# A change to a kernel

A Trainium2 kernel in Tile. Each change is traced through the code before it is run; then its result is given, and at the end why.

## The inputs

The reference program's inputs, by name, type and shape:

~~~text
L0_attn_u: float32 [8, 512, 256]
L0_attn_in_proj_w: float32 [1552, 256]
L0_attn_conv_w: float32 [1024, 1, 4]
L0_attn_conv_b: float32 [1024]
L0_attn_dt_bias: float32 [8]
L0_attn_A_log: float32 [8]
L0_attn_D: float32 [8]
L0_attn_fc_D_w: float32 [8, 512]
L0_attn_norm_w: float32 [512]
L0_attn_out_proj_w: float32 [256, 512]
L0_ffn_Wr: float32 [256, 8]
L0_ffn_br: float32 [8]
L0_ffn_W1: float32 [8, 256, 1024]
L0_ffn_b1: float32 [8, 1024]
L0_ffn_W2: float32 [8, 1024, 256]
L0_ffn_b2: float32 [8, 256]
L1_attn_Wq: float32 [256, 256]
L1_attn_Wk: float32 [256, 256]
L1_attn_Wv: float32 [256, 256]
L1_attn_Wo: float32 [256, 256]
L1_attn_W_down_kv: float32 [256, 64]
L1_attn_W_up_k: float32 [64, 256]
L1_attn_W_up_v: float32 [64, 256]
L1_ffn_router_w: float32 [8, 256]
L1_ffn_router_b: float32 [8]
L1_ffn_experts_inter: float32 [7, 256, 1024]
L1_ffn_experts_out: float32 [7, 1024, 256]
~~~

## The kernel

This version passes the check below. Parts that the changes do not touch are left out, as marked.

~~~python
from contextlib import ExitStack
import concourse.bass as bass
import concourse.tile as tile
from concourse import mybir
from concourse._compat import with_exitstack
from concourse.masks import make_identity
FP = mybir.dt.float32
I32 = mybir.dt.int32
AF = mybir.ActivationFunctionType
ALU = mybir.AluOpType
AX = mybir.AxisListType
PSUM = bass.MemoryType.PSUM
DRAM = bass.MemoryType.DRAM
P = 128
B, S, DM = 8, 512, 256
NT = B * S
NTILE = NT // P
TPB = S // P
KC = DM // P
EPS = 1e-5
DI, NH, HD, DS = 512, 8, 64, 128
HC = DI // P
NXBC = 8
NE, FF = 8, 1024
FC = FF // P
NBLK = (NT + NE * (P - 1)) // P
CAP = NT // NE
NE1 = NE - 1
NSLOT1 = NE1 * CAP
HALF = CAP // 2
AH, AD, DL = 16, 16, 64
VW = AH * (AD + 1) + 16
CLAMP = 10000.0
DECAY = 0.01 * 0.01
def bc(ap, axis, shape):
    return ap.unsqueeze(axis).to_broadcast(shape)
@with_exitstack
def tile_kernel(ctx: ExitStack, tc: tile.TileContext, t, out: bass.AP):
    nc = tc.nc
    V, A, G, T, Y = nc.vector, nc.scalar, nc.gpsimd, nc.tensor, nc.sync
    const = ctx.enter_context(tc.tile_pool(name="const", bufs=1))
    res = ctx.enter_context(tc.tile_pool(name="res", bufs=1))
    dram = ctx.enter_context(tc.tile_pool(name="dram", bufs=1, space=DRAM))
    def ctile(name, shape, dtype=FP, pool=None):
        return (pool or const).tile(shape, dtype, name=name, tag=name)
    def load(name, shape, pool=None):
        w = ctile("w_" + name, shape, pool=pool)
        Y.dma_start(out=w, in_=t[name])
        return w
    ident = ctile("ident", [P, P])
    make_identity(nc, ident)
    ones = ctile("ones", [P, P])
    G.memset(ones, 1.0)
    def triangle(name, op, cm, step):
        m = ctile(name, [P, P])
        G.affine_select(out=m, in_=ones, pattern=[[step, P]], compare_op=op, fill=0.0, base=0, channel_multiplier=cm)
        return m
# ... lines 58 to 62 left out
    G.iota(pidx, pattern=[[0, 1]], base=0, channel_multiplier=1, allow_small_or_imprecise_dtypes=True)
    iota_e = ctile("iota_e", [P, NE])
    G.iota(iota_e, pattern=[[1, NE]], base=-NE, channel_multiplier=0, allow_small_or_imprecise_dtypes=True)
    iota_t = ctile("iota_t", [P, NTILE])
    G.iota(iota_t, pattern=[[P, NTILE]], base=0, channel_multiplier=0, allow_small_or_imprecise_dtypes=True)
    iota_b = ctile("iota_b", [P, NBLK])
    G.iota(iota_b, pattern=[[1, NBLK]], base=0, channel_multiplier=0, allow_small_or_imprecise_dtypes=True)
    zero = ctile("zero", [P, DM])
    G.memset(zero, 0.0)
    x_sb = res.tile([P, NTILE, DM], FP, name="x_sb", tag="x_sb")
    xnT = res.tile([P, KC, NT], FP, name="xnT", tag="xnT")
    xd0 = dram.tile([NBLK * P, DM], FP, name="xd0", tag="xd0")
    yd0 = dram.tile([NBLK * P, DM], FP, name="yd0", tag="yd0")
    xd1 = dram.tile([NSLOT1, DM], FP, name="xd1", tag="xd1")
    yd1 = dram.tile([NSLOT1 + 1, DM], FP, name="yd1", tag="yd1")
    for b in range(B):
# ... lines 79 to 81 left out
        )
    def clear(dst, rows):
        n = rows // P
        A.dma_start(out=dst.rearrange("(p r) d -> p r d", p=P), in_=bc(zero, 1, [P, n, DM]))
    clear(xd0, NBLK * P)
    clear(xd1, NSLOT1)
    A.dma_start(out=yd1[NSLOT1 : NSLOT1 + 1, :], in_=zero[0:1, :])
    def norm_and_project(xn, w_proj, n_proj, proj, pool, psum):
        for b in range(B):
            mv = pool.tile([P, TPB, 2], FP, name="mv", tag="mv")
            for c in range(TPB):
                st = pool.tile([P, 6], FP, name="st", tag="st", bufs=4)
                V.bn_stats(st, x_sb[:, b * TPB + c, :])
                V.bn_aggr(mv[:, c, :], st)
            ve = pool.tile([P, TPB], FP, name="ve", tag="ve")
# ... lines 97 to 103 left out
            for k in range(KC):
                tp = psum.tile([P, S], FP, name="tp", tag="tp", bufs=3)
# ... lines 106 to 108 left out
            pp = psum.tile([P, TPB, n_proj], FP, name="pp", tag="pp", bufs=2)
# ... lines 110 to 116 left out
    def rsqrt(pool, v, shape):
        sq = pool.tile(shape, FP, name="rq_s", tag="rq_s")
        A.activation(sq, v, AF.Sqrt)
        r = pool.tile(shape, FP, name="rq_r", tag="rq_r")
        V.reciprocal(r, sq)
        h = pool.tile(shape, FP, name="rq_h", tag="rq_h")
        V.tensor_tensor(h, r, r, ALU.mult)
        V.tensor_tensor(h, h, v, ALU.mult)
        V.tensor_scalar(h, h, -0.5, 1.5, ALU.mult, ALU.add)
        V.tensor_tensor(r, r, h, ALU.mult)
        return r
    E3 = [P, NTILE, NE]
    def softmax_experts(pool, logits, bias):
        pr = pool.tile(E3, FP, name="pr", tag="pr")
        V.tensor_tensor(pr, logits, bc(bias, 1, E3), ALU.add)
        m = pool.tile([P, NTILE], FP, name="sm_m", tag="sm_m")
        V.tensor_reduce(m, pr, AX.X, ALU.max)
        V.tensor_tensor(pr, pr, bc(m, 2, E3), ALU.subtract)
        A.activation(pr, pr, AF.Exp)
        V.tensor_reduce(m, pr, AX.X, ALU.add)
        V.reciprocal(m, m)
        V.tensor_tensor(pr, pr, bc(m, 2, E3), ALU.mult)
        return pr
    def first_max(pool, pr, tag):
        m = pool.tile([P, NTILE], FP, name="fm_m" + tag, tag="fm_m" + tag)
        V.tensor_reduce(m, pr, AX.X, ALU.max)
        oh = pool.tile(E3, FP, name="fm_o" + tag, tag="fm_o" + tag)
        V.tensor_tensor(oh, pr, bc(m, 2, E3), ALU.is_equal)
        V.tensor_tensor(oh, oh, bc(iota_e, 1, E3), ALU.mult)
        i = pool.tile([P, NTILE], FP, name="fm_i" + tag, tag="fm_i" + tag)
        V.tensor_reduce(i, oh, AX.X, ALU.min)
        V.tensor_tensor(oh, bc(i, 2, E3), bc(iota_e, 1, E3), ALU.is_equal)
        return m, oh
    def ranks(pool, psum, mask):
        flat = mask.rearrange("p t e -> p (t e)")
        pre = psum.tile([P, NTILE * NE], FP, name="pre", tag="pp", bufs=2)
        T.matmul(pre, row_lt, flat, start=True, stop=True)
        tot = psum.tile([P, NTILE * NE], FP, name="tot", tag="pp", bufs=2)
        T.matmul(tot, ones, flat, start=True, stop=True)
        total = pool.tile(E3, FP, name="rk_t", tag="rk_t")
# ... lines 157 to 159 left out
        while sh < NTILE:
            nxt = pool.tile(E3, FP, name="rk_c", tag="rk_c", bufs=2)
# ... lines 162 to 165 left out
        rank = pool.tile(E3, FP, name="rk_r", tag="rk_r")
        V.tensor_tensor(rank, cum, total, ALU.subtract)
        V.tensor_tensor(rank, rank, pre.rearrange("p (t e) -> p t e", e=NE), ALU.add)
        n = pool.tile([P, NE], FP, name="rk_n", tag="rk_n")
        V.tensor_copy(n, cum[:, NTILE - 1, :])
        return rank, n
    def slots_of(pool, oh, where, tag):
        pick = pool.tile(E3, FP, name="so_p", tag="so_p")
        V.tensor_tensor(pick, oh, where, ALU.mult)
        s = pool.tile([P, NTILE], FP, name="so_s" + tag, tag="so_s" + tag)
        V.tensor_reduce(s, pick, AX.X, ALU.add)
        return s
    l0 = ctx.enter_context(ExitStack())
    l0c = l0.enter_context(tc.tile_pool(name="l0c", bufs=1))
# ... lines 180 to 194 left out
    sel = l0c.tile([NH, HC, P], FP, name="sel", tag="sel")
# ... lines 196 to 204 left out
    dt = l0c.tile(D3, FP, name="dt", tag="dt")
    da = l0c.tile(D3, FP, name="da", tag="da")
    gate = l0c.tile([P, NTILE], FP, name="gate", tag="gate")
    slot0 = l0c.tile([P, NTILE], I32, name="slot0", tag="slot0")
    w_idx = l0c.tile([P, NBLK], I32, name="w_idx", tag="w_idx")
    blk_oh = l0c.tile([NE, NBLK], FP, name="blk_oh", tag="blk_oh")
    xs = ctx.enter_context(ExitStack())
    xn = xs.enter_context(tc.tile_pool(name="x0", bufs=1, side="right")).tile(
        [P, NTILE, DM], FP, name="xn0", tag="xn0"
    )
    with tc.tile_pool(name="r0", bufs=2) as pool, tc.tile_pool(name="r0b", bufs=1) as big, tc.tile_pool(
        name="r0p", bufs=2, space=PSUM
    ) as psum:
        proj = big.tile([P, NTILE, 2 * NH + NE], FP, name="proj0", tag="proj0")
# ... lines 219 to 223 left out
        over = big.tile([P, NE, NTILE], FP, name="over", tag="over")
        V.tensor_tensor(over, bc(n, 2, [P, NE, NTILE]), bc(iota_t, 1, [P, NE, NTILE]), ALU.is_gt)
        nb = big.tile([P, NE], FP, name="nb", tag="nb")
        V.tensor_reduce(nb, over, AX.X, ALU.add)
        end = big.tile([P, NE], FP, name="end", tag="end")
# ... lines 229 to 231 left out
        first = big.tile([P, NE], FP, name="first", tag="first")
# ... lines 233 to 237 left out
        past = big.tile(B3, FP, name="past", tag="past")
        V.tensor_tensor(past, bc(end[:, : NE - 1], 1, B3), bc(iota_b, 2, B3), ALU.is_le)
        be = big.tile([P, NBLK], FP, name="be", tag="be")
# ... lines 241 to 249 left out
        v = big.tile(D3, FP, name="sp_v", tag="sp_v")
        V.tensor_tensor(v, proj[:, :, : 2 * NH], bc(dt_bias, 1, D3), ALU.add)
        u = big.tile(D3, FP, name="sp_u", tag="sp_u")
        A.activation(u, v, AF.Abs)
        A.activation(u, u, AF.Exp, scale=-1.0)
        z = big.tile(D3, FP, name="sp_z", tag="sp_z")
# ... lines 256 to 258 left out
        z2 = big.tile(D3, FP, name="sp_z2", tag="sp_z2")
# ... lines 260 to 269 left out
        ea = big.tile([P, 2 * NH], FP, name="ea", tag="ea")
# ... lines 271 to 273 left out
    with tc.tile_pool(name="m1", bufs=1) as p1, tc.tile_pool(name="m2", bufs=2) as p2, tc.tile_pool(
        name="mp", bufs=1, space=PSUM
    ) as psum, ExitStack() as es:
        def bank(name, shape):
            return psum.tile(shape, FP, name=name, tag="bank", bufs=4)
        def banks(name, shape):
            return psum.tile(shape, FP, name=name, tag="banks", bufs=2)
        def expert_block(j):
            xd = e2.tile([P, DM], FP, name="xd", tag="xd")
            Y.dma_start(out=xd, in_=xd0[j * P : (j + 1) * P, :])
            gat = dict(in_offset=bass.IndirectOffsetOnAxis(ap=w_idx[:, j : j + 1], axis=0), out_offset=None)
            w1 = e2.tile([P, KC * FF], FP, name="w1", tag="w1")
            G.indirect_dma_start(out=w1, in_=t["w1"], bounds_check=NE * P - 1, oob_is_err=False, **gat)
            w2 = e1.tile([P, FC * DM], FP, name="w2", tag="w2")
            G.indirect_dma_start(out=w2, in_=t["w2"], bounds_check=NE * P - 1, oob_is_err=False, **gat)
            b1 = e2.tile([P, FC], FP, name="b1", tag="b1")
            G.indirect_dma_start(out=b1, in_=t["b1"], bounds_check=NE * P - 1, oob_is_err=False, **gat)
            ohb = e2.tile([NE, P], FP, name="ohb", tag="ohb")
# ... lines 292 to 295 left out
            xdT = e2.tile([P, DM], FP, name="xdT", tag="xdT")
            A.copy(xdT, tp)
            hp = banks("h_ps", [P, FC, P])
            hT = e1.tile([P, FC, P], FP, name="hT", tag="hT")
# ... lines 300 to 314 left out
            yo = e2.tile([P, DM], FP, name="yo", tag="yo")
            A.copy(yo, yp)
            Y.dma_start(out=yd0[j * P : (j + 1) * P, :], in_=yo)
        def scan_chunk(c, d, b, xc, x_tok, b_tok, st, yT, step):
# ... lines 319 to 325 left out
            HP = [P, NH, HD]
            au = p1.tile(H3, FP, name="au", tag="au")
# ... lines 328 to 334 left out
            mt = p2.tile(H3, FP, name="mt", tag="mt")
# ... lines 336 to 338 left out
            cbm = p2.tile([P, P], FP, name="cbm", tag="cbm")
            V.tensor_tensor(cbm, cb, msk, ALU.mult)
            V.tensor_tensor(mt, mt, bc(cbm, 1, H3), ALU.mult)
            xdt = p2.tile([P, DI], FP, name="xdt", tag="xdt")
# ... lines 343 to 357 left out
            if not first:
                ar = p1.tile([P, NH, HD], FP, name="ar", tag="ar")
# ... lines 360 to 366 left out
                ex = p2.tile([P, HC, P], FP, name="ex", tag="ex")
# ... lines 368 to 373 left out
            if not last:
# ... lines 375 to 377 left out
                dec = p2.tile([P, 2, NH], FP, name="dec", tag="dec")
                A.activation(dec, dp, AF.Exp)
                xdd = p1.tile([P, DI], FP, name="xdd", tag="xdd")
# ... lines 381 to 392 left out
        def state_space(b):
            toks = slice(b * S, (b + 1) * S)
            zs = p1.tile([P, HC, S], FP, name="zs", tag="zs")
            xc = p1.tile([P, NXBC, S], FP, name="xc", tag="xc")
            for o in range(HC + NXBC):
# ... lines 398 to 406 left out
                cv = p2.tile([P, S], FP, name="cv", tag="cv")
# ... lines 408 to 413 left out
            x_tok = p1.tile([P, TPB, DI], FP, name="x_tok", tag="x_tok")
            b_tok = p1.tile([P, TPB, 2, P], FP, name="b_tok", tag="b_tok")
# ... lines 416 to 425 left out
            yT = p1.tile([P, HC, S], FP, name="yT", tag="yT")
# ... lines 427 to 429 left out
            fd = p1.tile([NH, S], FP, name="fd", tag="fd")
# ... lines 431 to 439 left out
            st = [p1.tile([P, DI], FP, name=f"st{d}", tag=f"st{d}") for d in range(2)]
# ... lines 441 to 452 left out
            ms = p2.tile([P, TPB], FP, name="ms", tag="ms")
# ... lines 454 to 461 left out
        done = 0
        for b in range(B):
            state_space(b)
            if b == 0:
                xs.close()
                e1 = es.enter_context(tc.tile_pool(name="e1", bufs=1, side="right"))
                e2 = es.enter_context(tc.tile_pool(name="e2", bufs=2, side="right"))
# ... lines 469 to 474 left out
            for i in range(NTILE - TPB if b == B - 1 else 0, NTILE if b == B - 1 else NTILE - TPB):
                yg = e2.tile([P, DM], FP, name="yg", tag="xd")
# ... lines 477 to 484 left out
    l1c = ctx.enter_context(tc.tile_pool(name="l1c", bufs=1))
    w_r = load("w_r", [P, KC, NE], l1c)
    rb = load("rb", [P, NE], l1c)
# ... lines 488 to 493 left out
    Y.dma_start(out=hv[:DL, :, :AD], in_=t["w_uv"])
    G.memset(hv[DL : DL + 1, :, AD : AD + 1], 1.0)
    NBAND = 2 * S - P
    band = l1c.tile([P, NBAND], FP, name="band", tag="band")
    G.iota(band, pattern=[[1, NBAND]], base=P - S, channel_multiplier=-1, allow_small_or_imprecise_dtypes=True)
    A.activation(band, band, AF.Abs)
    A.activation(band, band, AF.Exp, scale=-DECAY)
    slot1 = [l1c.tile([P, NTILE], I32, name=f"slot1{k}", tag=f"slot1{k}") for k in range(2)]
    wsel = [l1c.tile([P, NTILE], FP, name=f"wsel{k}", tag=f"wsel{k}") for k in range(2)]
    xn = xs.enter_context(tc.tile_pool(name="x1", bufs=1, side="right")).tile(
        [P, NTILE, DM], FP, name="xn1", tag="xn1"
    )
    with tc.tile_pool(name="r1", bufs=2) as pool, tc.tile_pool(name="r1b", bufs=1) as big, tc.tile_pool(
        name="r1p", bufs=2, space=PSUM
    ) as psum:
        proj = big.tile([P, NTILE, NE], FP, name="proj1", tag="proj1")
# ... lines 510 to 512 left out
        rest = big.tile(E3, FP, name="rest", tag="rest")
# ... lines 514 to 516 left out
        mask = big.tile(E3, FP, name="mask", tag="mask")
        for m, oh in ((m1, oh1), (m2, oh2)):
            pos = big.tile([P, NTILE], FP, name="pos", tag="pos")
# ... lines 520 to 522 left out
        rank, _ = ranks(big, psum, mask)
        noop = big.tile([P, NTILE], FP, name="noop", tag="noop")
        V.tensor_tensor(noop, pr[:, :, NE1], mask[:, :, NE1], ALU.mult)
        valid = big.tile(E3, FP, name="valid", tag="valid")
        V.tensor_scalar(valid, rank, float(CAP), None, ALU.is_lt)
        G.memset(valid[:, :, NE1 : NE1 + 1], 0.0)
        base = big.tile([P, NE], FP, name="base", tag="base")
        V.tensor_scalar(base, iota_e, float(CAP), float(NE * CAP - NSLOT1), ALU.mult, ALU.add)
        V.tensor_tensor(rank, rank, bc(base, 1, E3), ALU.add)
        for k, (m, oh) in enumerate(((m1, oh1), (m2, oh2))):
            V.tensor_tensor(oh, oh, valid, ALU.mult)
            sl = slots_of(big, oh, rank, "k")
            V.tensor_scalar(sl, sl, float(NSLOT1), None, ALU.add)
            V.tensor_copy(slot1[k], sl)
            V.tensor_copy(wsel[k], slots_of(big, oh, pr, "w"))
        for i in range(NTILE):
            xi = x_sb[:, i, :]
            V.scalar_tensor_tensor(xi, xn[:, i, :], noop[:, i : i + 1], xi, ALU.mult, ALU.add)
            for k in range(2):
                G.indirect_dma_start(
                    out=xd1, out_offset=bass.IndirectOffsetOnAxis(ap=slot1[k][:, i : i + 1], axis=0),
                    in_=xn[:, i, :], in_offset=None, bounds_check=NSLOT1 - 1, oob_is_err=False,
                )
    with tc.tile_pool(name="a1", bufs=1) as p1, tc.tile_pool(name="a2", bufs=2) as p2, tc.tile_pool(
        name="ap", bufs=1, space=PSUM
    ) as psum, ExitStack() as es:
        def bank(name, shape):
            return psum.tile(shape, FP, name=name, tag="bank", bufs=1)
        w_kv = p1.tile([P, KC, DL], FP, name="w_kv", tag="w_kv")
        w_kt = p2.tile([P, KC, DM], FP, name="w_kt", tag="qT", bufs=6)
        Y.dma_start(out=w_kt, in_=t["w_kt"])
        w_vt = p2.tile([P, KC, DM], FP, name="w_vt", tag="kT", bufs=6)
        Y.dma_start(out=w_vt, in_=t["w_vt"])
        w_dn = p1.tile([P, KC, DL], FP, name="w_dn", tag="w_dn")
        Y.dma_start(out=w_dn, in_=t["w_dn"])
        V.tensor_tensor(w_kt, w_kt, w_vt, ALU.add)
        for k in range(KC):
            wp = bank("wp", [P, DL])
            for o in range(KC):
                T.matmul(wp, w_kt[:, o, k * P : (k + 1) * P], w_dn[:, o, :], start=(o == 0), stop=(o == KC - 1))
            V.tensor_copy(w_kv[:, k, :], wp)
        def expert(e):
            w1 = e1.tile([P, KC, FF], FP, name="e_w1", tag="e_w1")
            Y.dma_start(out=w1, in_=t["ei"][e])
            w2 = e1.tile([P, FC, DM], FP, name="e_w2", tag="e_w2")
            Y.dma_start(out=w2, in_=t["eo"][e])
            for half in range(2):
                at = slice(e * CAP + half * HALF, e * CAP + (half + 1) * HALF)
                xd = e2.tile([P, 2, DM], FP, name="e_xd", tag="e_rows")
                Y.dma_start(out=xd, in_=xd1[at, :].rearrange("(c p) d -> p c d", p=P))
                xdT = e1.tile([P, KC, HALF], FP, name="e_xdT", tag="e_xdT")
                tp = bank("e_tp", [P, KC, HALF])
                for k in range(KC):
                    for c in range(2):
                        T.transpose(tp[:, k, c * P : (c + 1) * P], xd[:, c, k * P : (k + 1) * P], ident)
                A.copy(xdT, tp)
                yield
                hT = e1.tile([P, FC, HALF], FP, name="e_hT", tag="e_hT")
                for f in range(FC):
                    hp = bank("e_hp", [P, HALF])
                    for k in range(KC):
                        T.matmul(hp, w1[:, k, f * P : (f + 1) * P], xdT[:, k, :], start=(k == 0), stop=(k == KC - 1))
                    A.activation(hT[:, f, :], hp, AF.Relu)
                    yield
                yo = e2.tile([P, 2, DM], FP, name="e_yo", tag="e_rows")
                for c in range(2):
                    yp = bank("e_yp", [P, DM])
                    for f in range(FC):
                        T.matmul(yp, hT[:, f, c * P : (c + 1) * P], w2[:, f, :], start=(f == 0), stop=(f == FC - 1))
                        if f % 2 == 1 and f < FC - 1:
                            yield
                    A.copy(yo[:, c, :], yp)
                    yield
                Y.dma_start(out=yd1[at, :].rearrange("(c p) d -> p c d", p=P), in_=yo)
        def project(b, got):
            toks = slice(b * S, (b + 1) * S)
            lp = bank("lp", [DL, S])
            for k in range(KC):
                T.matmul(lp, w_kv[:, k, :], xnT[:, k, toks], start=(k == 0), stop=(k == KC - 1))
            lat = p1.tile([DL + 1, S], FP, name="lat", tag="lat")
            G.memset(lat[DL : DL + 1, :], 1.0)
            A.copy(lat[:DL, :], lp)
            yield
            for n in ("q", "k"):
                flat = p1.tile([P, KC, S], FP, name=n + "c", tag="qkc")
                for o in range(KC):
                    ps = bank(n + "p", [P, S])
                    if n == "q":
                        for k in range(KC):
                            T.matmul(
                                ps, w_q[:, k, o * P : (o + 1) * P], xnT[:, k, toks],
                                start=(k == 0), stop=(k == KC - 1),
                            )
                        A.mul(flat[:, o, :], ps, 1.0 / 16.0)
                    else:
                        T.matmul(ps, w_uk[:, o * P : (o + 1) * P], lat[:DL, :], start=True, stop=True)
                        A.copy(flat[:, o, :], ps)
                    yield
                rows = dram.tile([DM, S], FP, name=n + "d", tag=n + "d", bufs=2)
                Y.dma_start(out=rows.rearrange("(o p) s -> p o s", p=P), in_=flat)
                for g in range(4):
                    wide = p2.tile([P, S], FP, name=n + "T", tag=n + "T", bufs=6)
                    for i in range(4):
                        h = 4 * g + i
                        Y.dma_start(out=wide[32 * i : 32 * i + AD, :], in_=rows[h * AD : (h + 1) * AD, :])
                    got.append(wide)
            vt = p2.tile([P, TPB, VW], FP, name="vt", tag="vt")
            for c in range(TPB):
                vp = bank("vp", [P, VW])
                T.matmul(vp, lat[:, c * P : (c + 1) * P], w_uv, start=True, stop=True)
                A.copy(vt[:, c, :], vp)
                yield
            got.append(vt)
        def finish(b, oT):
            for c in range(TPB):
                fp = bank("fin", [P, DM])
                for j in range(KC):
                    T.matmul(fp, oT[:, j, c * P : (c + 1) * P], w_o[:, j, :], start=(j == 0), stop=(j == KC - 1))
                xi = x_sb[:, b * TPB + c, :]
                V.tensor_tensor(xi, xi, fp, ALU.add)
                yield
            finished.add(b)
            if b in combined:
                send(b)
        def send(b):
            for i in range(b * TPB, (b + 1) * TPB):
                Y.dma_start(out=out[i * P : (i + 1) * P, :], in_=x_sb[:, i, :])
        def combine(b):
            for i in range(b * TPB, (b + 1) * TPB):
                xi = x_sb[:, i, :]
                for k in range(2):
                    yg = e2.tile([P, DM], FP, name="yg1", tag="yg1")
                    G.indirect_dma_start(
                        out=yg, out_offset=None, in_=yd1,
                        in_offset=bass.IndirectOffsetOnAxis(ap=slot1[k][:, i : i + 1], axis=0),
                        bounds_check=NSLOT1, oob_is_err=False,
                    )
                    V.scalar_tensor_tensor(xi, yg, wsel[k][:, i : i + 1], xi, ALU.mult, ALU.add)
                yield
            combined.add(b)
            if b in finished:
                send(b)
        class Step:
            def __init__(self, b, g, c, inputs):
                self.b, self.g, self.c = b, g, c
                self.q, self.k, self.v = inputs[g], inputs[4 + g], inputs[8]
            def scores(self):
                cols = slice(self.c * P, (self.c + 1) * P)
                self.sp = [psum.tile([P, S], FP, name="s_ps", tag="s_ps", bufs=4) for _ in range(4)]
                for i in range(4):
                    r = slice(32 * i, 32 * i + AD)
                    T.matmul(self.sp[i], self.q[r, cols], self.k[r, :], start=True, stop=True)
            def softmax(self):
                at = S - P - self.c * P
                self.p = []
                for i in range(4):
                    s1 = p2.tile([P, S], FP, name="s1", tag="s1", bufs=8)
                    V.tensor_scalar(s1, self.sp[i], -CLAMP, CLAMP, ALU.max, ALU.min)
                    mx = p2.tile([P, 1], FP, name="mx", tag="mx", bufs=4)
                    V.tensor_tensor_reduce(
                        out=s1, in0=s1, in1=band[:, at : at + S], scale=1.0,
                        scalar=-3.0e38, op0=ALU.mult, op1=ALU.max, accum_out=mx,
                    )
                    ng = p2.tile([P, 1], FP, name="ng", tag="ng", bufs=4)
                    G.tensor_scalar(ng, mx, -1.0, None, ALU.mult)
                    A.activation(s1, s1, AF.Exp, bias=ng)
                    self.p.append(s1)
            def transpose(self, pT, heads):
                cc = self.c % 2
                for i in heads:
                    pp = psum.tile([P, TPB, P], FP, name="p_ps", tag="p_ps", bufs=2)
                    for k in range(TPB):
                        T.transpose(pp[:, k, :], self.p[i][:, k * P : (k + 1) * P], ident)
                    A.copy(pT[i][:, :, cc * P : (cc + 1) * P], pp)
            def values(self, pT, op, ks):
                half = self.c // 2
                for k in ks:
                    for i in range(4):
                        h = 4 * self.g + i
                        T.matmul(
                            op[32 * i : 32 * i + 32, half * 2 * P : (half + 1) * 2 * P],
                            self.v[:, k, h * (AD + 1) : h * (AD + 1) + 32], pT[i][:, k, :],
                            start=(k == 0), stop=(k == TPB - 1),
                        )
        def divide(g, op, od, rd, oT):
            os = p1.tile([P, S], FP, name="os", tag="os")
            V.tensor_copy(os, op)
            Y.dma_start(out=od[g].rearrange("i r s -> (i r) s"), in_=os)
            if g % 2 == 0:
                return
            j = g // 2
            sm = p2.tile([P, 32], FP, name="sm", tag="sm")
            for gg in range(2):
                Y.dma_start(out=oT[64 * gg : 64 * gg + 64, j, :], in_=od[2 * j + gg, :, :AD, :])
                Y.dma_start(
                    out=sm[64 * gg : 64 * gg + 64, :],
                    in_=od[2 * j + gg, :, AD, :].rearrange("i (p f) -> i p f", f=32),
                )
            V.reciprocal(sm, sm)
            Y.dma_start(out=rd[8 * j : 8 * j + 8, :].rearrange("h (p f) -> (h p) f", f=32), in_=sm)
            rb = p1.tile([P, S], FP, name="rb", tag="rb")
            Y.dma_start(out=rb, in_=bc(rd[8 * j : 8 * j + 8, :], 1, [8, AD, S]))
            G.tensor_tensor(oT[:, j, :], oT[:, j, :], rb, ALU.mult)
        got = []
        for _ in project(0, got):
            pass
        xs.close()
        e1 = es.enter_context(tc.tile_pool(name="f1", bufs=1, side="right"))
        e2 = es.enter_context(tc.tile_pool(name="f2", bufs=2, side="right"))
        with tc.manual_schedule(engines={mybir.EngineType.PE}):
            finished, combined = set(), set()
            urgent, idle, rows = [], [expert(e) for e in range(NE1)], [combine(b) for b in range(B)]
            def fill(n=1):
                for _ in range(n):
                    while queue := urgent or idle:
                        try:
                            next(queue[0])
                            break
                        except StopIteration:
                            queue.pop(0)
            def gather():
                try:
                    next(rows[0])
                except StopIteration:
                    rows.pop(0)
            steps = [(b, g, c) for b in range(B) for g in range(4) for c in range(TPB)]
            step = Step(*steps[0], got)
            step.scores()
            step.softmax()
            behind = None
            coming = []
            for n, (b, g, c) in enumerate(steps):
                if g == 0 and c == 0:
                    od = dram.tile([4, 4, 32, S], FP, name="od", tag="od", bufs=2)
                    rd = dram.tile([AH, S], FP, name="rd", tag="rd", bufs=2)
                    oT = p1.tile([P, KC, S], FP, name="oT", tag="oT")
                if g == 1 and c == 0 and b + 1 < B:
                    coming = []
                    urgent.append(project(b + 1, coming))
                if c == 0:
                    op = psum.tile([P, S], FP, name="o_ps", tag="o_ps", bufs=1)
                if c % 2 == 0:
                    pT = [p2.tile([P, TPB, 2 * P], FP, name="pT", tag="pT", bufs=7) for _ in range(4)]
                last = n + 1 == len(steps)
                if not last:
                    if steps[n + 1][1:] == (0, 0):
                        while urgent:
                            fill()
                        got = coming
                    ahead = Step(*steps[n + 1], got)
                    ahead.scores()
                    ahead.softmax()
                begun = n >= 6
                if begun:
                    fill(2)
                if behind:
                    behind(range(2) if c % 2 == 0 else range(2, 4))
                    if c % 2 == 1:
                        behind = None
                if begun:
                    fill()
                step.transpose(pT, (0, 1))
                if begun:
                    fill()
                step.transpose(pT, (2, 3))
                if c % 2 == 1:
                    def behind(ks, step=step, pT=pT, op=op, oT=oT, od=od, rd=rd):
                        step.values(pT, op, ks)
                        if ks[-1] == TPB - 1 and step.c == TPB - 1:
                            divide(step.g, op, od, rd, oT)
                            if step.g == 3:
                                urgent.append(finish(step.b, oT))
                    if last:
                        behind(range(4))
                if not last:
                    step = ahead
                if not idle and rows:
                    gather()
            while urgent or idle:
                fill()
            while rows:
                gather()
def layout(i):
    import numpy as np
    def rows(w):
        return w.reshape(-1, P, w.shape[-1]).transpose(1, 0, 2)
    def cols(v):
        return v.reshape(-1, P).T
    def every(v):
        return np.tile(v[None, :], (P, 1))
    w_in = i["L0_attn_in_proj_w"].T
    n_in = w_in.shape[1] - 2 * NH
    a = {
        "u": i["L0_attn_u"].reshape(NT, DM),
        "w_in": rows(w_in[:, :n_in]),
        "w_small": rows(np.concatenate([w_in[:, n_in:], i["L0_ffn_Wr"]], axis=1)),
        "w_out": rows(i["L0_attn_out_proj_w"].T),
        "norm_w": cols(i["L0_attn_norm_w"]),
        "conv_w": rows(i["L0_attn_conv_w"].reshape(-1, 4)),
        "conv_b": cols(i["L0_attn_conv_b"]),
        "d_rep": cols(np.repeat(i["L0_attn_D"], HD)),
        "d_col": i["L0_attn_D"].reshape(NH, 1),
        "fcd": rows(i["L0_attn_fc_D_w"].T),
        "dt_bias": every(np.tile(i["L0_attn_dt_bias"], 2)),
        "a_log": every(np.tile(i["L0_attn_A_log"], 2)),
        "br": every(i["L0_ffn_br"]),
        "b2": i["L0_ffn_b2"],
        "w1": i["L0_ffn_W1"].reshape(NE, KC, P, FF).transpose(0, 2, 1, 3).reshape(NE * P, KC * FF),
        "w2": i["L0_ffn_W2"].reshape(NE, FC, P, DM).transpose(0, 2, 1, 3).reshape(NE * P, FC * DM),
        "b1": i["L0_ffn_b1"].reshape(NE, FC, P).transpose(0, 2, 1).reshape(NE * P, FC),
        "w_r": rows(i["L1_ffn_router_w"].T),
        "rb": every(i["L1_ffn_router_b"]),
        "w_q": rows(i["L1_attn_Wq"]),
        "w_kt": rows(i["L1_attn_Wk"].T),
        "w_vt": rows(i["L1_attn_Wv"].T),
        "w_o": rows(i["L1_attn_Wo"]),
        "w_dn": rows(i["L1_attn_W_down_kv"]),
        "w_uk": i["L1_attn_W_up_k"],
        "w_uv": i["L1_attn_W_up_v"].reshape(DL, AH, AD),
        "ei": i["L1_ffn_experts_inter"].reshape(NE1, KC, P, FF).transpose(0, 2, 1, 3),
        "eo": i["L1_ffn_experts_out"].reshape(NE1, FC, P, DM).transpose(0, 2, 1, 3),
    }
    return {k: np.ascontiguousarray(v) for k, v in a.items()}
def build(arrays):
    import concourse.bacc as bacc
    nc = bacc.Bacc("TRN2", target_bir_lowering=False, num_devices=1)
    t = {
        k: nc.dram_tensor(f"in_{k}_dram", v.shape, mybir.dt.from_np(v.dtype), kind="ExternalInput").ap()
        for k, v in arrays.items()
    }
    out = nc.dram_tensor("out_0_dram", (NT, DM), FP, kind="ExternalOutput").ap()
    with tile.TileContext(nc) as tc:
        tile_kernel(tc, t, out)
    return nc
def kernel(**inputs):
    import numpy as np
    from concourse.bass_utils import run_bass_kernel_spmd
    arrays = layout({k: np.asarray(v) for k, v in inputs.items()})
    nc = build(arrays)
    r = run_bass_kernel_spmd(nc, [{f"in_{k}_dram": v for k, v in arrays.items()}], core_ids=[0])
    return r.results[0]["out_0_dram"].reshape(B, S, DM)
~~~

## The check

Each version is built for the chip and then run in the instruction-level simulator with its race detector on. The run must end, and the outputs must be finite and agree with the reference within bounds. A version can fail by a data race, a semaphore race, a deadlock, NaN or inf, wrong values, a read of memory that it has not written, or a refusal by the build. The simulator fills memory that was never written with NaN and refuses most reads of bytes that still belong to an earlier tile. Tile gives a tile its slot at its first write; tiles of one tag take their slots in the order in which the code first writes them, while other ready work may be reordered; a deadlock over slots is found when the kernel is built.

## Change 1, to the kernel above

~~~diff
--- before.py
+++ after.py
@@ -561,39 +561,54 @@
             for o in range(KC):
                 T.matmul(wp, w_kt[:, o, k * P : (k + 1) * P], w_dn[:, o, :], start=(o == 0), stop=(o == KC - 1))
             V.tensor_copy(w_kv[:, k, :], wp)
-        def expert(e):
+        def expert_rows(e, half):
+            at = slice(e * CAP + half * HALF, e * CAP + (half + 1) * HALF)
+            xd = e2.tile([P, 2, DM], FP, name="e_xd", tag="e_rows")
+            Y.dma_start(out=xd, in_=xd1[at, :].rearrange("(c p) d -> p c d", p=P))
+            return xd
+        def expert_w1(e):
             w1 = e1.tile([P, KC, FF], FP, name="e_w1", tag="e_w1")
             Y.dma_start(out=w1, in_=t["ei"][e])
-            w2 = e1.tile([P, FC, DM], FP, name="e_w2", tag="e_w2")
-            Y.dma_start(out=w2, in_=t["eo"][e])
-            for half in range(2):
-                at = slice(e * CAP + half * HALF, e * CAP + (half + 1) * HALF)
-                xd = e2.tile([P, 2, DM], FP, name="e_xd", tag="e_rows")
-                Y.dma_start(out=xd, in_=xd1[at, :].rearrange("(c p) d -> p c d", p=P))
-                xdT = e1.tile([P, KC, HALF], FP, name="e_xdT", tag="e_xdT")
-                tp = bank("e_tp", [P, KC, HALF])
-                for k in range(KC):
+            return w1
+        def experts():
+            w1, xd = expert_w1(0), expert_rows(0, 0)
+            for e in range(NE1):
+                w2 = e1.tile([P, FC, DM], FP, name="e_w2", tag="e_w2")
+                Y.dma_start(out=w2, in_=t["eo"][e])
+                for half in range(2):
+                    at = slice(e * CAP + half * HALF, e * CAP + (half + 1) * HALF)
+                    xdT = e1.tile([P, KC, HALF], FP, name="e_xdT", tag="e_xdT")
+                    tp = bank("e_tp", [P, KC, HALF])
+                    for k in range(KC):
+                        for c in range(2):
+                            T.transpose(tp[:, k, c * P : (c + 1) * P], xd[:, c, k * P : (k + 1) * P], ident)
+                    A.copy(xdT, tp)
+                    yield
+                    hT = e1.tile([P, FC, HALF], FP, name="e_hT", tag="e_hT")
+                    for f in range(FC):
+                        hp = bank("e_hp", [P, HALF])
+                        for k in range(KC):
+                            T.matmul(
+                                hp, w1[:, k, f * P : (f + 1) * P], xdT[:, k, :], start=(k == 0), stop=(k == KC - 1)
+                            )
+                        A.activation(hT[:, f, :], hp, AF.Relu)
+                        yield
+                    if half == 0:
+                        xd = expert_rows(e, 1)
+                    elif e + 1 < NE1:
+                        w1, xd = expert_w1(e + 1), expert_rows(e + 1, 0)
+                    yo = e2.tile([P, 2, DM], FP, name="e_yo", tag="e_rows")
                     for c in range(2):
-                        T.transpose(tp[:, k, c * P : (c + 1) * P], xd[:, c, k * P : (k + 1) * P], ident)
-                A.copy(xdT, tp)
-                yield
-                hT = e1.tile([P, FC, HALF], FP, name="e_hT", tag="e_hT")
-                for f in range(FC):
-                    hp = bank("e_hp", [P, HALF])
-                    for k in range(KC):
-                        T.matmul(hp, w1[:, k, f * P : (f + 1) * P], xdT[:, k, :], start=(k == 0), stop=(k == KC - 1))
-                    A.activation(hT[:, f, :], hp, AF.Relu)
-                    yield
-                yo = e2.tile([P, 2, DM], FP, name="e_yo", tag="e_rows")
-                for c in range(2):
-                    yp = bank("e_yp", [P, DM])
-                    for f in range(FC):
-                        T.matmul(yp, hT[:, f, c * P : (c + 1) * P], w2[:, f, :], start=(f == 0), stop=(f == FC - 1))
-                        if f % 2 == 1 and f < FC - 1:
-                            yield
-                    A.copy(yo[:, c, :], yp)
-                    yield
-                Y.dma_start(out=yd1[at, :].rearrange("(c p) d -> p c d", p=P), in_=yo)
+                        yp = bank("e_yp", [P, DM])
+                        for f in range(FC):
+                            T.matmul(
+                                yp, hT[:, f, c * P : (c + 1) * P], w2[:, f, :], start=(f == 0), stop=(f == FC - 1)
+                            )
+                            if f % 2 == 1 and f < FC - 1:
+                                yield
+                        A.copy(yo[:, c, :], yp)
+                        yield
+                    Y.dma_start(out=yd1[at, :].rearrange("(c p) d -> p c d", p=P), in_=yo)
         def project(b, got):
             toks = slice(b * S, (b + 1) * S)
             lp = bank("lp", [DL, S])
@@ -638,8 +653,10 @@
                 fp = bank("fin", [P, DM])
                 for j in range(KC):
                     T.matmul(fp, oT[:, j, c * P : (c + 1) * P], w_o[:, j, :], start=(j == 0), stop=(j == KC - 1))
+                fo = e2.tile([P, DM], FP, name="fo", tag="row1", bufs=4)
+                A.copy(fo, fp)
                 xi = x_sb[:, b * TPB + c, :]
-                V.tensor_tensor(xi, xi, fp, ALU.add)
+                G.tensor_tensor(xi, xi, fo, ALU.add)
                 yield
             finished.add(b)
             if b in combined:
@@ -647,46 +664,56 @@
         def send(b):
             for i in range(b * TPB, (b + 1) * TPB):
                 Y.dma_start(out=out[i * P : (i + 1) * P, :], in_=x_sb[:, i, :])
-        def combine(b):
-            for i in range(b * TPB, (b + 1) * TPB):
-                xi = x_sb[:, i, :]
+        def combine():
+            held = []
+            for i in range(NTILE):
+                held.append((i, [e2.tile([P, DM], FP, name="yg1", tag="row1", bufs=4) for _ in range(2)]))
                 for k in range(2):
-                    yg = e2.tile([P, DM], FP, name="yg1", tag="yg1")
                     G.indirect_dma_start(
-                        out=yg, out_offset=None, in_=yd1,
+                        out=held[-1][1][k], out_offset=None, in_=yd1,
                         in_offset=bass.IndirectOffsetOnAxis(ap=slot1[k][:, i : i + 1], axis=0),
                         bounds_check=NSLOT1, oob_is_err=False,
                     )
-                    V.scalar_tensor_tensor(xi, yg, wsel[k][:, i : i + 1], xi, ALU.mult, ALU.add)
                 yield
-            combined.add(b)
-            if b in finished:
-                send(b)
+                if i:
+                    add(*held.pop(0))
+            add(*held.pop(0))
+        def add(i, yg):
+            xi = x_sb[:, i, :]
+            for k in range(2):
+                V.scalar_tensor_tensor(xi, yg[k], wsel[k][:, i : i + 1], xi, ALU.mult, ALU.add)
+            b = i // TPB
+            if i % TPB == TPB - 1:
+                combined.add(b)
+                if b in finished:
+                    send(b)
         class Step:
             def __init__(self, b, g, c, inputs):
                 self.b, self.g, self.c = b, g, c
                 self.q, self.k, self.v = inputs[g], inputs[4 + g], inputs[8]
             def scores(self):
                 cols = slice(self.c * P, (self.c + 1) * P)
-                self.sp = [psum.tile([P, S], FP, name="s_ps", tag="s_ps", bufs=4) for _ in range(4)]
+                at = S - P - self.c * P
+                sp = [psum.tile([P, S], FP, name="s_ps", tag="s_ps", bufs=4) for _ in range(4)]
                 for i in range(4):
                     r = slice(32 * i, 32 * i + AD)
-                    T.matmul(self.sp[i], self.q[r, cols], self.k[r, :], start=True, stop=True)
-            def softmax(self):
-                at = S - P - self.c * P
-                self.p = []
+                    T.matmul(sp[i], self.q[r, cols], self.k[r, :], start=True, stop=True)
+                self.p = [p2.tile([P, S], FP, name="s1", tag="s1", bufs=12) for _ in range(4)]
+                self.ng = []
                 for i in range(4):
-                    s1 = p2.tile([P, S], FP, name="s1", tag="s1", bufs=8)
-                    V.tensor_scalar(s1, self.sp[i], -CLAMP, CLAMP, ALU.max, ALU.min)
-                    mx = p2.tile([P, 1], FP, name="mx", tag="mx", bufs=4)
+                    V.tensor_scalar(self.p[i], sp[i], -CLAMP, CLAMP, ALU.max, ALU.min)
+                for i in range(4):
+                    mx = p2.tile([P, 1], FP, name="mx", tag="mx", bufs=12)
                     V.tensor_tensor_reduce(
-                        out=s1, in0=s1, in1=band[:, at : at + S], scale=1.0,
+                        out=self.p[i], in0=self.p[i], in1=band[:, at : at + S], scale=1.0,
                         scalar=-3.0e38, op0=ALU.mult, op1=ALU.max, accum_out=mx,
                     )
-                    ng = p2.tile([P, 1], FP, name="ng", tag="ng", bufs=4)
+                    ng = p2.tile([P, 1], FP, name="ng", tag="ng", bufs=12)
                     G.tensor_scalar(ng, mx, -1.0, None, ALU.mult)
-                    A.activation(s1, s1, AF.Exp, bias=ng)
-                    self.p.append(s1)
+                    self.ng.append(ng)
+            def exps(self, heads):
+                for i in heads:
+                    A.activation(self.p[i], self.p[i], AF.Exp, bias=self.ng[i])
             def transpose(self, pT, heads):
                 cc = self.c % 2
                 for i in heads:
@@ -694,9 +721,9 @@
                     for k in range(TPB):
                         T.transpose(pp[:, k, :], self.p[i][:, k * P : (k + 1) * P], ident)
                     A.copy(pT[i][:, :, cc * P : (cc + 1) * P], pp)
-            def values(self, pT, op, ks):
+            def values(self, pT, op):
                 half = self.c // 2
-                for k in ks:
+                for k in range(TPB):
                     for i in range(4):
                         h = 4 * self.g + i
                         T.matmul(
@@ -704,13 +731,17 @@
                             self.v[:, k, h * (AD + 1) : h * (AD + 1) + 32], pT[i][:, k, :],
                             start=(k == 0), stop=(k == TPB - 1),
                         )
-        def divide(g, op, od, rd, oT):
-            os = p1.tile([P, S], FP, name="os", tag="os")
-            V.tensor_copy(os, op)
+        def divide(b, g, op, od, rd, held):
+            os = p1.tile([P, S], FP, name="os", tag="row", bufs=2)
+            A.copy(os, op)
             Y.dma_start(out=od[g].rearrange("i r s -> (i r) s"), in_=os)
+            yield
             if g % 2 == 0:
                 return
             j = g // 2
+            if j == 0:
+                held.append(p1.tile([P, KC, S], FP, name="oT", tag="oT"))
+            oT = held[0]
             sm = p2.tile([P, 32], FP, name="sm", tag="sm")
             for gg in range(2):
                 Y.dma_start(out=oT[64 * gg : 64 * gg + 64, j, :], in_=od[2 * j + gg, :, :AD, :])
@@ -718,90 +749,95 @@
                     out=sm[64 * gg : 64 * gg + 64, :],
                     in_=od[2 * j + gg, :, AD, :].rearrange("i (p f) -> i p f", f=32),
                 )
+            yield
             V.reciprocal(sm, sm)
             Y.dma_start(out=rd[8 * j : 8 * j + 8, :].rearrange("h (p f) -> (h p) f", f=32), in_=sm)
-            rb = p1.tile([P, S], FP, name="rb", tag="rb")
+            rb = p1.tile([P, S], FP, name="rb", tag="row", bufs=2)
             Y.dma_start(out=rb, in_=bc(rd[8 * j : 8 * j + 8, :], 1, [8, AD, S]))
+            yield
+            yield
             G.tensor_tensor(oT[:, j, :], oT[:, j, :], rb, ALU.mult)
+            yield
+            if g == 3:
+                urgent.insert(0, finish(b, oT))
         got = []
         for _ in project(0, got):
             pass
         xs.close()
         e1 = es.enter_context(tc.tile_pool(name="f1", bufs=1, side="right"))
         e2 = es.enter_context(tc.tile_pool(name="f2", bufs=2, side="right"))
-        with tc.manual_schedule(engines={mybir.EngineType.PE}):
+        ENG = mybir.EngineType
+        with tc.manual_schedule(engines={ENG.PE, ENG.DVE, ENG.Activation, ENG.Pool, ENG.SP}):
             finished, combined = set(), set()
-            urgent, idle, rows = [], [expert(e) for e in range(NE1)], [combine(b) for b in range(B)]
-            def fill(n=1):
-                for _ in range(n):
-                    while queue := urgent or idle:
-                        try:
-                            next(queue[0])
-                            break
-                        except StopIteration:
-                            queue.pop(0)
-            def gather():
-                try:
-                    next(rows[0])
-                except StopIteration:
-                    rows.pop(0)
+            urgent, idle, chains = [], [experts()], []
+            rows = combine()
+            def fill():
+                while queue := urgent or idle:
+                    try:
+                        next(queue[0])
+                        return True
+                    except StopIteration:
+                        queue.pop(0)
+                return False
             steps = [(b, g, c) for b in range(B) for g in range(4) for c in range(TPB)]
-            step = Step(*steps[0], got)
-            step.scores()
-            step.softmax()
-            behind = None
-            coming = []
-            for n, (b, g, c) in enumerate(steps):
-                if g == 0 and c == 0:
-                    od = dram.tile([4, 4, 32, S], FP, name="od", tag="od", bufs=2)
-                    rd = dram.tile([AH, S], FP, name="rd", tag="rd", bufs=2)
-                    oT = p1.tile([P, KC, S], FP, name="oT", tag="oT")
-                if g == 1 and c == 0 and b + 1 < B:
-                    coming = []
-                    urgent.append(project(b + 1, coming))
-                if c == 0:
-                    op = psum.tile([P, S], FP, name="o_ps", tag="o_ps", bufs=1)
-                if c % 2 == 0:
-                    pT = [p2.tile([P, TPB, 2 * P], FP, name="pT", tag="pT", bufs=7) for _ in range(4)]
-                last = n + 1 == len(steps)
-                if not last:
-                    if steps[n + 1][1:] == (0, 0):
-                        while urgent:
-                            fill()
-                        got = coming
-                    ahead = Step(*steps[n + 1], got)
-                    ahead.scores()
-                    ahead.softmax()
+            N = len(steps)
+            done = []
+            pT, op, pair = {}, {}, None
+            inputs = {0: got}
+            for n in range(N + 3):
+                if n < N:
+                    b, g, c = steps[n]
+                    if (g, c) == (1, 0) and b + 1 < B:
+                        inputs[b + 1] = []
+                        urgent.append(project(b + 1, inputs[b + 1]))
+                    if (g, c) == (0, 0):
+                        od = dram.tile([4, 4, 32, S], FP, name="od", tag="od", bufs=2)
+                        rd = dram.tile([AH, S], FP, name="rd", tag="rd", bufs=2)
+                        scratch = (od, rd, [])
+                    now = Step(b, g, c, inputs[b])
+                    now.scratch = scratch
+                    done.append(now)
+                    now.scores()
+                for chain in list(chains):
+                    if next(chain, "end") == "end":
+                        chains.remove(chain)
                 begun = n >= 6
                 if begun:
-                    fill(2)
-                if behind:
-                    behind(range(2) if c % 2 == 0 else range(2, 4))
-                    if c % 2 == 1:
-                        behind = None
+                    fill()
+                if 1 <= n <= N:
+                    done[n - 1].exps((0, 1))
+                m = n - 2
+                if m >= 0 and m % 2 == 0 and m >= 2:
+                    s = done[m - 1]
+                    if s.c == 1:
+                        s_op = psum.tile([P, S], FP, name="o_ps", tag="o_ps", bufs=1)
+                    s.values(s_pT, s_op)
+                    if s.c == TPB - 1:
+                        chains.append(divide(s.b, s.g, s_op, *s.scratch))
+                        next(chains[-1])
+                if 0 <= m < N:
+                    if m % 2 == 0:
+                        s_pT = [p2.tile([P, TPB, 2 * P], FP, name="pT", tag="pT", bufs=5) for _ in range(4)]
+                    done[m].transpose(s_pT, (0, 1))
                 if begun:
                     fill()
-                step.transpose(pT, (0, 1))
+                if 1 <= n <= N:
+                    done[n - 1].exps((2,))
+                if 0 <= m < N:
+                    done[m].transpose(s_pT, (2, 3))
+                if 1 <= n <= N:
+                    done[n - 1].exps((3,))
                 if begun:
-                    fill()
-                step.transpose(pT, (2, 3))
-                if c % 2 == 1:
-                    def behind(ks, step=step, pT=pT, op=op, oT=oT, od=od, rd=rd):
-                        step.values(pT, op, ks)
-                        if ks[-1] == TPB - 1 and step.c == TPB - 1:
-                            divide(step.g, op, od, rd, oT)
-                            if step.g == 3:
-                                urgent.append(finish(step.b, oT))
-                    if last:
-                        behind(range(4))
-                if not last:
-                    step = ahead
-                if not idle and rows:
-                    gather()
-            while urgent or idle:
-                fill()
-            while rows:
-                gather()
+                    if not fill():
+                        next(rows, None)
+                    if n % 2 and not fill():
+                        next(rows, None)
+            while fill() or chains:
+                for chain in list(chains):
+                    if next(chain, "end") == "end":
+                        chains.remove(chain)
+            for _ in rows:
+                pass
 def layout(i):
     import numpy as np
     def rows(w):
~~~

### Trace

1. The diff, hunk by hunk.
 - `expert(e)` becomes one generator, `experts()`. It prefetches `e_w1` (1 buffer) and `e_rows` (2 buffers) and still uses `bank` (PSUM, `bufs=1`).
 - `finish` copies `fp` to `fo` (tag `row1`, 4 buffers), and `G.tensor_tensor` adds it.
 - `combine()` becomes one generator over 32 tiles with a held list, also on `row1`.
 - `scores` absorbs the softmax. Tags `s1`, `mx`, `ng` get 12 buffers, and `exps` is split off.
 - `values` loses `ks`. `divide` becomes a generator with tag `row` (2 buffers) and allocates `oT` itself.
 - `manual_schedule` covers PE, DVE, Activation, Pool and SP. The step loop and the number of `fill()` calls per step change; `pT` goes from 7 to 5 buffers.

2. New operands. `G.tensor_tensor(xi, xi, fo, ALU.add)` has only SBUF operands. This matters because the Trainium skill's PSUM page says GpSimd cannot access PSUM, and `fo` is written first by `A.copy(fo, fp)`. `A.copy(os, op)` reads PSUM on ScalarE, which is allowed. Closed.

3. `e_rows`, two slots. The first writes run xd(0,0), xd(0,1), yo(0,0), xd(1,0), yo(0,1). The tile yo(0,0) takes the slot of xd(0,0), whose transposes come earlier in PE order. xd(1,0) takes that of xd(0,1), also transposed by then. yo(0,1) takes that of yo(0,0), whose store comes earlier on SP. `e_w1` for e+1 is loaded after the eighth `hp` of half 1, and `e_w2` after the last `yp`. Each slot waits only on earlier code, so these close.

4. `s1`, 12 slots, which is 3 steps of 4. At step n, `scores` needs the tiles of step n-3, and those were transposed at step n-1 (m = n-3). Closed. `pT`, 5 slots: at even m the previous pair's `s.values` precede the next pair's transposes. Closed. `oT`, 1 slot: batch 1's first `oT` write is in the chain at n=27, while `finish(0)` is inserted at n=23 and uses four fills there. Closed.

5. qT, 6 slots. Could SP, now kept in order, block? `project(2)` starts at n=20 and emits its q loads at n=21. Its fourth q tile takes the slot of batch 1's g=1 tile, last read by `scores` at n=23. The PE work before that needs expert rows and weights loaded around n=15 and `rb`, requested at n=20, all earlier on SP. The k copies need the `qkc` slot, freed by the store ahead of the wide loads. No cycle appears here.

6. `bank`, one slot, shared by `wp`, `e_tp`, `e_hp`, `e_yp`, `lp`, `qp`, `kp`, `vp`, `fin`. Which yields leave it open? In `experts`, `if f % 2 == 1 and f < FC - 1: yield` with FC=8 yields at f=1, 3, 5, when `yp` still lacks matmuls and its `A.copy`. One half has 1 + 8 + 2×(3+1) = 17 yields. Numbered 1 to 17, yields 10, 11, 12 and 14, 15, 16 hold the bank; the others leave it drained. Every yield of `project` and `finish` comes after the PSUM read.

7. Can another bank user start at such a yield? `while queue := urgent or idle` prefers `urgent`, so it can if `project` or `finish` enters then. How does the earlier code avoid it? From n=6 it has 4 fills per step, 64 per 16 steps. `project` takes 1+4+4 = 9 yields and `finish` 4, leaving 51 = 3×17 for experts, so the phase repeats each batch. At n=17 after `fill(2)` the expert count is 37, phase 3; at n=20 it is 43, phase 9. Both are drained. The safety was arithmetic, from the fill counts.

8. New fill counts. From n=6: one after the chains, one between the transposes, one in `if not fill()`, and one more where `n % 2`. That is 3 on even n and 4 on odd n, 56 per 16 steps. Less 13, experts get 43 per batch, and 43 mod 17 = 9, so the phase drifts.

9. By hand from the first trips. `project(1)` is appended at n=4. Its 9 fills are 3 at n=6, 4 at n=7, 2 at n=8; the third fill of n=8 pops it and gives expert count 1. Then the counts are n=9: 5, 10: 8, 11: 12, 12: 15, 13: 19, 14: 22, 15: 26, 16: 29, 17: 33, 18: 36, 19: 40. At n=20 `project(2)` is appended at count 40, phase 6. The bank is drained, so this switch is fine.

10. Where does `finish(0)` enter? Step 15 has its values at m=16, n=18, where the chain runs to its first yield. It resumes at n=19, 20, 21, 22 and inserts `finish` at n=23. `project(2)` takes 3+4+2 fills at n=20 to 22, and the third fill of n=22 makes the expert count 41, phase 7, drained. `finish(0)` takes the 4 fills of n=23. The counts go on: n=24: 44, 25: 48, 26: 51, 27: 55, 28: 58, 29: 62, 30: 65, 31: 69, 32: 72, 33: 76, 34: 79, 35: 83.

11. At n=36, (b, g, c) = (2, 1, 0) and b+1=3 < 8, so `project(3)` is appended. Count 83 = 4×17 + 15, phase 15: the experts stand at c=1, f=3, with four of the eight `yp` matmuls issued and no copy. Experts have 238 yields in all, so they are not exhausted. The first fill of n=36 therefore issues `T.matmul(lp, ...)`, a first write to tag `bank`.

12. Is there a second bank for it? `s_ps` 4 + `p_ps` 2 + `o_ps` 1 + `bank` 1 = 8 banks, and `bufs=1` is explicit. `lp` needs the release of `yp`, which needs the matmuls for f=4 to 7 and `A.copy(yo[:, c, :], yp)`. Those matmuls are later in PE code order, and PE is in `manual_schedule`, so they stay behind `lp`. PE waits on itself: a cycle, certain on every schedule.

13. Remaining places. `row1`: at a `combine` yield with i≥1, four gathered tiles are live, so an interleaved `fo` could also wait on later DVE work; that is only once the experts are exhausted, well after n=36. SBUF: `s1` adds 8 KiB, `pT` gives back 8 KiB and `row1` adds 2 KiB over `yg1`; the total cannot be formed from the printed lines. The lines left out do not touch tag `bank` of this pool.

14. Weighing. The `bank` cycle at n=36 is certain and is visible when slots are assigned. The possible `row1` wait comes later, and no race or illegal operand was found. The forecast is a deadlock over the single `bank` slot, found at build, because three and four fills per step break the multiple of 17 that kept `project` from entering in mid-accumulation.

Verdict before the run: it deadlocks (chance of passing: 4 in 100).

### Result

The version deadlocked.

~~~text
DeadlockException: Deadlock detected!
Tile lp_11759 (needed by I-11760, InstMatmult from kernel.py::616) is waiting for a slot of tag 'bank' of pool 'ap' (bufs=1); all of that tag's slots are held by e_yp_11718.
If the tiles on a line above must be live at the same time, raise bufs= for their tag or give some of them another tag.
  line 897, in kernel: nc = build(arrays)
  line 890, in build: with tile.TileContext(nc) as tc:
~~~

## Trying a fix

Steps 11 and 12 found it: the waiting lp_11759, needed by I-11760, is project(3)'s first bank tile at n=36, and e_yp_11718 is the half-summed yp. Experts must reach a drained yield before urgent work enters. Step 13's fo wait on row1 is mended too.

~~~diff
--- before.py
+++ after.py
@@ -606,5 +606,5 @@
                             )
                             if f % 2 == 1 and f < FC - 1:
-                                yield
+                                yield "partial"
                         A.copy(yo[:, c, :], yp)
                         yield
@@ -654,5 +654,5 @@
                 for j in range(KC):
                     T.matmul(fp, oT[:, j, c * P : (c + 1) * P], w_o[:, j, :], start=(j == 0), stop=(j == KC - 1))
-                fo = e2.tile([P, DM], FP, name="fo", tag="row1", bufs=4)
+                fo = e2.tile([P, DM], FP, name="fo", tag="fo", bufs=1)
                 A.copy(fo, fp)
                 xi = x_sb[:, b * TPB + c, :]
@@ -772,8 +772,10 @@
             urgent, idle, chains = [], [experts()], []
             rows = combine()
+            partial = False
             def fill():
-                while queue := urgent or idle:
+                nonlocal partial
+                while queue := (idle if partial else urgent or idle):
                     try:
-                        next(queue[0])
+                        partial = next(queue[0]) == "partial"
                         return True
                     except StopIteration:
~~~

Urgent work now waits at most three expert fills, so yp is copied before lp or fin needs bank; project and finish keep ample steps before their deadlines. The separate fo slot, freed by the earlier Pool add, removes the wait on four held gathers near n=103. It costs 1 KiB per partition; the left-out lines hide the exact space total, and another slot wait under five ordered engines remains possible. Chance of passing: 77 in 100.

The patched version passed the check.

The pass confirms that the three hunks together suffice: no slot deadlock remains and the extra `fo` space fits. The `fo` hunk was not tested alone, so the wait near n=103 rests on hand counting, and the patched version was not run on a chip. The patch cures the fault for the check. It gives up immediate priority for `urgent`, by at most three fills; no other printed place needs mending.

## Why change 1 failed

The deciding rule comes from the code and the build: a tile keeps its only slot until its last reader, and PE, under `manual_schedule`, keeps code order, so a write placed before the matmuls that finish the holder can never start. Before the change only arithmetic protected the same yield and queue: each batch's fills left experts 51 = 3×17, so the urgent generators entered at drained yields. The batch is a hand count, not part of the message.

On a chip. The build stops while the instructions are being ordered, so no program exists and nothing reaches a chip.

The trace in hindsight. The forecast of a deadlock was right, and by the real cause. Steps 6 to 12 decided it and hold, with step 11 placing the switch. Step 5 errs in one detail: the PE work before the `scores` of n=23 does not need `rb`, since `finish(0)` is inserted only after that step's `now.scores()`; its finding of no cycle does not depend on this.

Recounting gives the same figures: 17 yields per half, 238 in all, 9 and 4 for `project` and `finish`, phases 3 and 9 in the earlier kernel, counts 40, 41, 44 and 83, and 8 PSUM banks.

The doubt of step 13 about `row1` was not tested by itself: the build stopped earlier, and the patched version gives `fo` its own slot. By hand count it was a real second wait. The SBUF total that step 13 left open fits in the patched version, with 1 KiB per partition more than in the failing one. No deciding step rested on left-out lines.

To carry over. When a change alters how often interleaved generators are resumed under a fixed engine order, list the yields at which tiles with uses still to come hold every slot of their tag, in PSUM or in SBUF, and check whether another generator can ask for a tile of that tag there, ahead of those uses.
